# A change to a kernel

A Trainium2 kernel in raw Bass. Each change is traced through the code before it is run; then its result is given, and at the end why.

## The inputs

From the reference program:

~~~python
kernel_name = 'mk_prb_d2_jaxref_r8_1f216a'
~~~

The reference program's inputs, by name, type and shape:

~~~text
L0_attn_x: float32 [8, 512, 128]
L0_attn_Wq: float32 [128, 128]
L0_attn_Wk: float32 [128, 128]
L0_attn_Wv: float32 [128, 128]
L0_attn_Wproj: float32 [128, 128]
L0_attn_lambda_q1: float32 [4]
L0_attn_lambda_k1: float32 [4]
L0_attn_lambda_q2: float32 [4]
L0_attn_lambda_k2: float32 [4]
L0_ffn_weight: float32 [128, 128]
L0_ffn_bias: float32 [128]
L1_attn_Wq: float32 [128, 128]
L1_attn_Wk: float32 [128, 128]
L1_attn_Wv: float32 [128, 128]
L1_attn_Wo: float32 [128, 128]
L1_attn_bo: float32 [128]
L1_ffn_Wqkv: float32 [6, 128, 3072]
L1_ffn_q_scale: float32 [6, 64]
L1_ffn_k_scale: float32 [6, 64]
L1_ffn_Wo: float32 [6, 1024, 128]
L1_ffn_ln_g: float32 [6, 128]
L1_ffn_ln_b: float32 [6, 128]
L1_ffn_W1: float32 [6, 128, 682]
L1_ffn_b1: float32 [6, 682]
L1_ffn_W2: float32 [6, 341, 128]
L1_ffn_b2: float32 [6, 128]
~~~

## The kernel

This version passes the check below. Parts that the changes do not touch are left out, as marked.

~~~python
from contextlib import ExitStack
import numpy as np
import concourse.bass as bass
from concourse import mybir
F32 = mybir.dt.float32
BF16 = mybir.dt.bfloat16
ALU = mybir.AluOpType
ACT = mybir.ActivationFunctionType
AX = mybir.AxisListType
P = 128
D = 128
B = 8
T = 512
NT = T // P
SLOTS = NT + 1
NEG = -1e30
H = 16
HD = D // H
# ... lines 19 to 24 stand in the diff
WIN = 32
DI = int(D * 4 * 2 / 3)
DCH = 3
DLAST = DI - 2 * P
LAMBDA_INIT = 0.8 - 0.6 * float(np.exp(-0.3 * 1))
MAGIC = 1.5 * 2.0 ** 23
PAIRS = B // 2
C_ID, C_SH, C_ED, C_BAND, C_TRI, C_PREV = 0, 128, 256, 384, 512, 640
C_ROT = 672
C_XP = C_ROT + 2 * NT * HD
C_ALL = C_XP + 4 * NT * DH
def constants():
    c = np.zeros((P, C_ALL), np.float32)
    i = np.arange(P)
    c[:, C_ID:C_ID + P] = np.eye(P)
# ... lines 40 to 49 left out
    rot = np.stack([np.concatenate([np.cos(a), np.cos(a)], -1),
                    np.concatenate([np.sin(a), -np.sin(a)], -1)], 1)
    c[:, C_ROT:C_XP] = rot.reshape(P, -1)
    half = np.arange(0, DH, 2)
# ... lines 54 to 60 left out
def program(nc, x, consts, wqkv0, wproj0, wff0, rows0, wqkv1, wo1, wqkv, wo, qkscale, w1, w2, cols, b2, out):
    with ExitStack() as outer:
        def sb(name, shape, dt=F32, ctx=outer):
            return ctx.enter_context(nc.sbuf_tensor(name, shape, dt))
        PS = outer.enter_context(nc.psum_tensor("PS", [P, 8, 512], F32))
        CT = sb("CT", [P, C_ALL])
        ident = CT[:, C_ID:C_ID + P]
        identb = sb("identb", [P, P], BF16)
# ... lines 69 to 71 left out
        nhalf = sb("nhalf", [P, 128])
        X1 = sb("X1", [P, B * NT, D])
        XL = sb("XL", [P, B, SLOTS, D])
        I32 = mybir.dt.int32
        def rsqrt(link, y, v, t):
            link(nc.vector.tensor_scalar(y.bitcast(I32), v.bitcast(I32), -0.5, float(0x5F3759DF), ALU.mult, ALU.add))
            for _ in range(3):
                link(nc.vector.tensor_tensor(t, y, y, ALU.mult))
                link(nc.vector.scalar_tensor_tensor(out=t, in0=t, scalar=-0.5, in1=v, op0=ALU.mult, op1=ALU.mult))
                link(nc.vector.scalar_tensor_tensor(out=y, in0=t, scalar=1.5, in1=y, op0=ALU.add, op1=ALU.mult))
# ... lines 82 to 86 left out
        def phase(ctx):
            mine = used[:]
            used.clear()
            def clear():
                with nc.Block() as block:
                    @block.gpsimd
                    def _(pool):
                        for s in mine:
                            pool.sem_clear(s)
# ... lines 96 to 122 stand in the diff
                    act.wait_ge(s_cen, b + 1)
# ... lines 124 to 134 stand in the diff
            WP0 = sb("WP0", [P, D], F32, ctx)
            WF0 = sb("WF0", [P, D], F32, ctx)
            WFT = sb("WFT", [P, D], F32, ctx)
            W1q = sb("W1q", [P, 3 * D], F32, ctx)
            WO1 = sb("WO1", [P, D], F32, ctx)
# ... lines 140 to 162 stand in the diff
            qa = sb("qa", [P, NT * D], F32, ctx)
            qb = sb("qb", [P, NT * D], F32, ctx)
            qc = sb("qc", [P, NT * D], F32, ctx)
            qs = sb("qs", [P, 2, 16], F32, ctx)
            with ExitStack() as c2:
                def sem(name):
                    return scoped(c2, name)
# ... lines 170 to 176 stand in the diff
                    xv = x.rearrange("b (t p) d -> p b t d", p=P)
                    for b in range(B):
                        sp.dma_start(X0[:, b * NT:b * NT + NT, :], xv[:, b]).then_inc(s_ld[b], 16)
                    for dst, src in ((CT, consts), (W0, wqkv0), (WP0, wproj0), (WF0, wff0), (ROWS, rows0), (W1q, wqkv1), (WO1, wo1)):
                        sp.dma_start(dst[:, :], src).then_inc(s_cst, 16)
                    sp.wait_ge(s_cst, 7 * 16)
# ... lines 183 to 195 stand in the diff
                    return scoped(c2, name)
                s_lam = sem("lambda_chain")
                s_exp = sem("lambda_exp")
                block = phase(c2)
                @block.vector
                def _(dve):
                    dve.tensor_copy(identb[:, :], ident)
# ... lines 203 to 205 left out
                    dve.tensor_tensor(qa[:, 0:8], lamv[:, 0:8], lamv[:, 8:16], ALU.mult).then_inc(s_lam, 1)
                    dve.wait_ge(s_lam, 1)
                    dve.tensor_reduce(lam[:, 0:2], qa[:, 0:8].rearrange("p (a c) -> p a c", a=2), AX.X, ALU.add).then_inc(s_lam, 1)
                    dve.wait_ge(s_exp, 1)
                    dve.tensor_tensor(lam[:, 4:5], lam[:, 3:4], lam[:, 2:3], ALU.subtract).then_inc(s_lam, 1)
                    dve.wait_ge(s_lam, 3)
                    dve.tensor_scalar(lam[:, 5:6], lam[:, 4:5], -LAMBDA_INIT, None, ALU.add).then_inc(s_lam, 1)
                @block.scalar
                def _(act):
                    act.wait_ge(s_lam, 2)
                    act.activation(lam[:, 2:4], lam[:, 0:2], ACT.Exp).then_inc(s_exp, 1)
            nlam = lam[:, 5:6]
            def fake_quant(link, src, dst, nblk):
# ... lines 219 to 222 left out
                wide = lambda t: t.unsqueeze(2).to_broadcast([P, nblk, 32])
# ... lines 224 to 242 left out
            with ExitStack() as c2:
                def sem(name):
                    return scoped(c2, name)
                s_ch, s_wt = sem("wquant_chain"), sem("wquant_transposed")
                block = phase(c2)
                @block.vector
                def _(dve):
                    n = [0]
                    def link(ins):
                        n[0] += 1
                        ins.then_inc(s_ch, 1)
                        dve.wait_ge(s_ch, n[0])
                    link(fake_quant(link, WF0[:, :], WF0[:, :], 4))
                    dve.wait_ge(s_wt, 1)
                    dve.tensor_copy(WFT[:, :], PS[:, 0, 0:P])
                @block.tensor
                def _(pe):
                    pe.wait_ge(s_ch, NQ)
                    pe.transpose(PS[:, 0, 0:P], WF0[:, :], ident).then_inc(s_wt, 1)
            def attention(first):
                with ExitStack() as c2:
# ... lines 264 to 273 stand in the diff
                    wqkv_, wo_, bias_ = (W0, WP0, bias0) if first else (W1q, WO1, bias1)
# ... lines 275 to 283 stand in the diff
                        return (0, T, 2 * T, T + 3 * P)[jt], jt * P
                    @block.gpsimd
                    def _(pool):
                        pool.memset(nhalf[:, 127:128], -0.5).then_inc(s_bt, 1)
# ... lines 288 to 305 stand in the diff
                                ins = pe.transpose(PS[:, 0, t * P:t * P + P], xs[:, t, :], ident)
                            ins.then_inc(s_xT, 1)
                            pe.wait_ge(s_xTr, b + 1)
                            for t in range(NT):
# ... lines 310 to 337 stand in the diff
                                    base = 3 * (h % 2)
# ... lines 339 to 384 stand in the diff
                            pe.wait_ge(s_ye, b + 1)
                            if first:
                                pe.wait_ge(s_xe, b + 1)
                            for t in range(NT):
                                o = PS[:, 2, t * P:t * P + P]
                                if first:
                                    pe.matmul(o, xdT[:, t * P:t * P + P], WFT[:, :], start=True, stop=False)
                                ins = pe.matmul(o, YT[:, t * P:t * P + P], wo_[:, :], start=not first, stop=True)
                            ins.then_inc(s_pr, 1)
                    @block.scalar
                    def _(act):
                        with act.Fori(0, B) as b:
                            act.wait_ge(s_xT, b + 1)
                            act.activation(xT[:, :], PS[:, 0, :], ACT.Copy).then_inc(s_xTr, 1)
# ... lines 399 to 427 stand in the diff
                            act.wait_ge(s_yt, b + 1)
                            act.activation(YT[:, :], PS[:, 0, :], ACT.Copy).then_inc(s_ye, 1)
                    @block.vector
                    def _(dve):
                        with dve.Fori(0, B) as b:
                            n = [0]
                            def link(ins):
# ... lines 435 to 518 stand in the diff
        with ExitStack() as ctx:
            XM = sb("XM", [P, B, SLOTS, D], F32, ctx)
# ... lines 521 to 534 left out
            A = two("ls_a", [P, 2 * INNER])
# ... lines 536 to 542 left out
            Y = [a[:, 0:INNER] for a in A]
# ... lines 544 to 547 left out
            rc = two("ls_rc", [P, H])
            st = two("ls_st", [P, NT])
            def sem(name):
                return scoped(ctx, name)
            def sems(name):
                return [scoped(ctx, f"{name}{s}") for s in range(2)]
            w_attn, w_ffn = sem("attn_weights"), sem("ffn_weights")
            free_attn, free_ffn = sem("attn_weights_free"), sem("ffn_weights_free")
            s_tab = sem("tables")
            s_xl, s_xm = sems("stream_new"), sems("stream_mid")
            s_sh, s_xu, s_xlo, s_xt, s_xe = sems("shifted"), sems("xs_upper"), sems("xs_lower"), sems("xs_transposed"), sems("xsT_sbuf")
            s_qk, s_sq, s_qn = sems("qk"), sems("squares_qk"), sems("qk_normal")
            s_v, s_ve, s_a, s_b, s_rot = sems("v"), sems("v_sbuf"), sems("cos_term"), sems("sin_term"), sems("rotated")
            s_qt, s_qe, s_kt, s_ke = sems("lq_transposed"), sems("lqT_sbuf"), sems("lk_transposed"), sems("lkT_sbuf")
            s_sp, s_spe, s_so, s_sub = sems("prev_scores"), sems("prev_sbuf"), sems("own_scores"), sems("less_max")
            s_pe, s_p, s_pp, s_pt, s_pte = sems("prev_exp"), sems("own_exp"), sems("prev_expT"), sems("expT"), sems("expT_sbuf")
            s_o, s_vp, s_yn, s_yt, s_ye, s_w = sems("weighted"), sems("prev_v"), sems("out_normal"), sems("out_T"), sems("outT_sbuf"), sems("attn_out")
# ... lines 565 to 571 left out
            block = phase(ctx)
            def bank(s, i, n=1):
# ... lines 574 to 576 left out
            def _(sp):
# ... lines 578 to 589 left out
            def _(pool):
                pool.memset(nhalf[:, 0:1], -0.5).then_inc(free_attn, 1)
                pool.memset(nhalf[:, 1:2], -0.5).then_inc(free_ffn, 1)
# ... lines 593 to 600 left out
                with pool.Fori(0, DEPTH) as l:
# ... lines 602 to 610 left out
                    with pool.Fori(0, PAIRS) as p:
                        m = l * PAIRS + p + 1
                        for s in range(2):
                            pool.wait_ge(s_xl[s], (l + 1) * PAIRS)
                            pool.wait_ge(s_xm[s], m * NT - NT + 1)
                            pool.tensor_copy(xs[s][:, :, 0:D // 2], XL[:, p + s * PAIRS, 1:SLOTS, 0:D // 2]).then_inc(s_xlo[s], 1)
# ... lines 617 to 830 left out
                        def link(s, ins):
                            k[s] += 1
                            ins.then_inc(ch[s], 1)
                            dve.wait_ge(ch[s], l * NB + p * NA + k[s])
# ... lines 835 to 892 left out
                        def link(s, ins):
                            k[s] += 1
                            ins.then_inc(ch[s], 1)
                            dve.wait_ge(ch[s], l * NB + p * NF + PAIRS * NA + k[s])
# ... lines 897 to 928 left out
            def _(dve):
                for b in range(B):
                    o = X1[:, b * NT:b * NT + NT, :]
                    dve.tensor_tensor(o, o, XL[:, b, 1:SLOTS, :], ALU.add).then_inc(s_f, 1)
            @block.sync
            def _(sp):
                ov = out.rearrange("b (t p) d -> p b t d", p=P)
                for b in range(B):
                    sp.wait_ge(s_f, b + 1)
                    sp.dma_start(ov[:, b], X1[:, b * NT:b * NT + NT, :]).then_inc(s_o, 16)
                sp.wait_ge(s_o, 16 * B)
# ... lines 940 to 947 left out
    qk = np.concatenate([a[lf + "q_scale"], a[lf + "k_scale"]], 1)
# ... lines 949 to 970 left out
~~~

## The check

Each version is built for the chip and then run in the instruction-level simulator with its race detector on. The run must end, and the outputs must be finite and agree with the reference within bounds. A version can fail by a data race, a semaphore race, a deadlock, NaN or inf, wrong values, a read of memory that it has not written, or a refusal by the build. The simulator fills memory that was never written with NaN and refuses most reads of bytes that still belong to an earlier tile.

## Change 1, to the kernel above

~~~diff
--- before.py
+++ after.py
@@ -19,6 +19,11 @@
 HV0 = 2 * HD
 NV0 = H // 2
 PAD = 32
+GH = P // PAD
+NG = H // GH
+PTN = 2 * GH
+KS = 9 * HD
+MROW = 96
 DEPTH = 6
 DH = 64
 INNER = H * DH
@@ -96,27 +101,36 @@
             ctx.callback(clear)
             return ctx.enter_context(nc.Block())
         def normalise_rows(block, src, sem, sums, sqs, loaded=None):
-            s_sum, s_cen, s_sq, s_var, s_pow, s_ch = sem
+            s_sum, s_cen, s_sq, s_ch = sem
+            mean, var, inv, tmp = (sums[:, i] for i in range(4))
             @block.vector
             def _(dve):
+                n = [0]
+                def link(ins):
+                    n[0] += 1
+                    ins.then_inc(s_ch, 1)
+                    dve.wait_ge(s_ch, n[0])
+                wide = lambda z: z.unsqueeze(2).to_broadcast([P, NT, D])
                 for b in range(B):
                     s = src[:, b * NT:b * NT + NT, :]
-                    o = XL[:, b, 1:SLOTS, :]
                     if loaded is not None:
                         dve.wait_ge(loaded[b], 16)
-                    dve.tensor_reduce(sums[:, b, :], s, AX.X, ALU.add).then_inc(s_ch, 1)
-                    dve.wait_ge(s_ch, 2 * b + 1)
-                    dve.tensor_scalar(sums[:, b, :], sums[:, b, :], -1.0 / D, None, ALU.mult).then_inc(s_ch, 1)
-                    dve.wait_ge(s_ch, 2 * b + 2)
-                    dve.tensor_tensor(o, s, sums[:, b, :].unsqueeze(2).to_broadcast([P, NT, D]), ALU.add).then_inc(s_cen, 1)
+                    link(dve.tensor_reduce(mean[:, b, :], s, AX.X, ALU.add))
+                    link(dve.tensor_scalar(mean[:, b, :], mean[:, b, :], -1.0 / D, None, ALU.mult))
+                    dve.tensor_tensor(XL[:, b, 1:SLOTS, :], s, wide(mean[:, b, :]), ALU.add).then_inc(s_cen, 1)
+                    if b:
+                        dve.wait_ge(s_sq, b)
+                        dve.tensor_reduce(var[:, b - 1, :], sqs[:, (b - 1) % 2, :, :], AX.X, ALU.add).then_inc(s_sum, 1)
+                dve.wait_ge(s_sq, B)
+                link(dve.tensor_reduce(var[:, B - 1, :], sqs[:, (B - 1) % 2, :, :], AX.X, ALU.add))
+                dve.wait_ge(s_sum, B - 1)
+                flat = lambda z: z.rearrange("p b t -> p (b t)")
+                link(dve.tensor_scalar(flat(var), flat(var), 1.0 / D, 1e-5, ALU.mult, ALU.add))
+                rsqrt(link, flat(inv), flat(var), flat(tmp))
+                dve.wait_ge(s_cen, B)
                 for b in range(B):
-                    dve.wait_ge(s_sq, b + 1)
-                    dve.tensor_reduce(sums[:, b, :], sqs[:, b % 2, :, :], AX.X, ALU.add).then_inc(s_sum, 1)
-                    dve.wait_ge(s_sum, b + 1)
-                    dve.tensor_scalar(sums[:, b, :], sums[:, b, :], 1.0 / D, 1e-5, ALU.mult, ALU.add).then_inc(s_var, 1)
-                    dve.wait_ge(s_pow, b + 1)
                     o = XL[:, b, 1:SLOTS, :]
-                    dve.tensor_tensor(o, o, sums[:, b, :].unsqueeze(2).to_broadcast([P, NT, D]), ALU.mult)
+                    dve.tensor_tensor(o, o, wide(inv[:, b, :]), ALU.mult)
             @block.scalar
             def _(act):
                 for b in range(B):
@@ -124,11 +138,6 @@
                     if b >= 2:
                         act.wait_ge(s_sum, b - 1)
                     act.activation(sqs[:, b % 2, :, :], XL[:, b, 1:SLOTS, :], ACT.Square).then_inc(s_sq, 1)
-            @block.gpsimd
-            def _(pool):
-                for b in range(B):
-                    pool.wait_ge(s_var, b + 1)
-                    pool.tensor_tensor(sums[:, b, :], sums[:, b, :], nhalf[:, 0:NT], ALU.pow).then_inc(s_pow, 1)
         with ExitStack() as ctx:
             X0 = sb("X0", [P, B * NT, D], F32, ctx)
             W0 = sb("W0", [P, 3 * D], F32, ctx)
@@ -140,23 +149,30 @@
             ROWS = sb("ROWS", [P, 2 * D + 16], F32, ctx)
             bias0, bias1, lamv = ROWS[:, 0:D], ROWS[:, D:2 * D], ROWS[:, 2 * D:]
             lam = sb("lam", [P, 8], F32, ctx)
-            sums = sb("sums", [P, B, NT], F32, ctx)
-            sqs = sb("sqs", [P, 2, NT, D], F32, ctx)
+            sums = sb("sums", [P, 4, B, NT], F32, ctx)
             xs = sb("xs", [P, NT, D], F32, ctx)
             xT = sb("xT", [P, T], F32, ctx)
-            sq = sb("sq", [P, NT, 2 * D], F32, ctx)
-            qn = sb("qn", [P, NT, 2 * D], F32, ctx)
-            ra = sb("ra", [P, NT, 2 * D], F32, ctx)
-            rms = sb("rms", [P, NT, 2 * H], F32, ctx)
-            QP = sb("QP", [P, NT, 2, H, PAD], F32, ctx)
-            QT = sb("QT", [P, 4, T], F32, ctx)
-            KT = sb("KT", [P, 4, T], F32, ctx)
-            V1 = sb("V1", [P, NT, NV0, HV0 + 1], F32, ctx)
-            V2 = sb("V2", [P, NT, H, HD + 1], F32, ctx)
-            PT = sb("PT", [P, 2, NT * T], F32, ctx)
+            rms = sb("rms", [P, 3, NT, 2 * H], F32, ctx)
+            SP = sb("SP", [P, 2, NT, H, 3, HD], BF16, ctx)
+            QT = sb("QT", [P, H, T], BF16, ctx)
+            KT = sb("KT", [P, H, T], BF16, ctx)
+            mxs = sb("mxs", [P, NT, GH], F32, ctx)
+            MXS = sb("MXS", [P, NT, GH, PAD], BF16, ctx)
+            MXT = sb("MXT", [P, T], BF16, ctx)
+            ONE = sb("ONE", [P, T], BF16, ctx)
+            V1 = sb("V1", [P, NT, NV0, PAD], F32, ctx)
+            V2 = sb("V2", [P, NT, H, PAD], F32, ctx)
+            PT = sb("PT", [P, PTN, NT * T], F32, ctx)
+            half = NT * T // 2
+            sq, ra = (PT[:, 0, i * half:(i + 1) * half].rearrange("p (t c) -> p t c", t=NT) for i in range(2))
+            qn = PT[:, 1, 0:half].rearrange("p (t c) -> p t c", t=NT)
+            PK = PT[:, 2:5, :].rearrange("p a n -> p (a n)")[:, 0:NT * H * KS].bitcast(BF16)
+            PK = PK.rearrange("p (a n k) -> p a n k", a=2, k=KS)
+            sqs = PT[:, 1, half:].rearrange("p (a t d) -> p a t d", a=2, t=NT)
+            OT = sb("OT", [P, T], F32, ctx)
             Y = sb("Y", [P, NT, D], F32, ctx)
-            yt = sb("yt", [P, NT, 4, HV0], F32, ctx)
-            rec = sb("rec", [P, 2, NT, 4], F32, ctx)
+            yt = sb("yt", [P, NT, GH, HV0], F32, ctx)
+            rec = sb("rec", [P, 2, NT, GH], F32, ctx)
             YT = sb("YT", [P, T], F32, ctx)
             xd = sb("xd", [P, NT, D], F32, ctx)
             xdT = sb("xdT", [P, T], F32, ctx)
@@ -170,7 +186,7 @@
                 s_ld = [sem(f"x_loaded{b}") for b in range(B)]
                 s_cst = sem("constants_loaded")
                 s_mem = sem("memsets_done")
-                names = [sem(n) for n in ("ln0_sum", "ln0_centred", "ln0_sq", "ln0_var", "ln0_pow", "ln0_chain")]
+                names = [sem(n) for n in ("ln0_sum", "ln0_centred", "ln0_sq", "ln0_chain")]
                 block = phase(c2)
                 @block.sync
                 def _(sp):
@@ -183,13 +199,19 @@
                 @block.gpsimd
                 def _(pool):
                     pool.memset(nhalf[:, :], -0.5).then_inc(s_mem, 1)
-                    pool.memset(QP[:, :, :, :, :], 0.0).then_inc(s_mem, 1)
-                    pool.memset(V1[:, :, :, :], 1.0).then_inc(s_mem, 1)
-                    pool.memset(V2[:, :, :, :], 1.0).then_inc(s_mem, 1)
+                    pool.memset(QT[:, :, :], 0.0).then_inc(s_mem, 1)
+                    pool.memset(KT[:, :, :], 0.0).then_inc(s_mem, 1)
+                    pool.memset(MXS[:, :, :, :], 0.0).then_inc(s_mem, 1)
+                    pool.memset(ONE[:, :], 1.0).then_inc(s_mem, 1)
+                    pool.memset(V1[:, :, :, :], 0.0).then_inc(s_mem, 1)
+                    pool.memset(V2[:, :, :, :], 0.0).then_inc(s_mem, 1)
                     for b in range(B):
                         pool.memset(XL[:, b, 0, :], 0.0).then_inc(s_mem, 1)
-                    pool.wait_ge(s_mem, 4 + B)
-                    pool.memset(QP[:, :, 1, :, HD:HD + 1], 1.0)
+                    pool.wait_ge(s_mem, 7 + B)
+                    pool.memset(KT[MROW:MROW + 3, :, :], 1.0).then_inc(s_mem, 1)
+                    pool.wait_ge(s_mem, 8 + B)
+                    pool.memset(V1[:, :, :, HV0:HV0 + 1], 1.0)
+                    pool.memset(V2[:, :, :, HD:HD + 1], 1.0)
                 normalise_rows(block, X0, names, sums, sqs, s_ld)
             with ExitStack() as c2:
                 def sem(name):
@@ -264,10 +286,13 @@
                     def sem(name):
                         return scoped(c2, f"a{0 if first else 1}_{name}")
                     s_xs, s_xT, s_xTr, s_qkv = sem("xs"), sem("xT"), sem("xT_sbuf"), sem("qkv")
-                    s_sq, s_ms, s_r, s_qp, s_ch = sem("squares"), sem("meansq"), sem("rms"), sem("qk_padded"), sem("dve_chain")
-                    s_qt, s_kt, s_qe, s_ke = sem("q_transposed"), sem("k_transposed"), sem("qT_sbuf"), sem("kT_sbuf")
-                    s_mp, s_mx, s_mxd, s_q2, s_q2e = sem("max_scores"), sem("max_taken"), sem("max_all"), sem("q_transposed2"), sem("qT2_sbuf")
-                    s_sc, s_ex, s_y, s_yn = sem("scores"), sem("exps"), sem("values_summed"), sem("heads_done")
+                    s_sq, s_spl, s_ch = sem("squares"), sem("parts"), sem("dve_chain")
+                    s_qp, s_kp = sem("q_repeated"), sem("k_repeated")
+                    s_qt, s_qe, s_ke = sem("qk_transposed"), sem("qT_sbuf"), sem("kT_sbuf")
+                    s_mp, s_mx, s_ms = sem("max_scores"), sem("max_taken"), sem("max_parts")
+                    s_mt, s_me, s_mc = sem("max_transposed"), sem("max_sbuf"), sem("max_rows")
+                    s_sc, s_ex, s_pv, s_pve = sem("scores"), sem("exps"), sem("values_summed"), sem("sums_sbuf")
+                    s_yg, s_yn = sem("group_transposed"), sem("group_normal")
                     s_yt, s_ye, s_xd, s_xt, s_xe = sem("y_transposed"), sem("yT_sbuf"), sem("xd"), sem("xd_transposed"), sem("xdT_sbuf")
                     s_pr, s_bt = sem("projected"), sem("batch_done")
                     block = phase(c2)
@@ -275,9 +300,9 @@
                     hv = HV0 if first else HD
                     V = V1 if first else V2
                     scale = float(HD) ** -0.5
-                    K = HD if first else HD + 1
-                    NC = 48 if first else 15
-                    GH = 4
+                    LAG = 0 if first else 1
+                    STEPS = NG + LAG + 2
+                    NC = 43 if first else 29
                     def keys(jt):
                         if not first:
                             return jt * T, 0
@@ -288,18 +313,14 @@
                         with pool.Fori(0, B) as b:
                             pool.wait_ge(s_bt, b + 1)
                             pool.tensor_copy(xs[:, :, :], XL[:, b, 1:SLOTS, :]).then_inc(s_xs, 1)
-                            if first:
-                                pool.wait_ge(s_ms, b + 1)
-                                pool.tensor_tensor(rms[:, :, :], rms[:, :, :],
-                                                   nhalf[:, :].rearrange("p (t h) -> p t h", t=NT), ALU.pow).then_inc(s_r, 1)
+                            if not first:
+                                for g in range(NG):
+                                    pool.wait_ge(s_me, b * NG + g + 1)
+                                    for i in range(GH):
+                                        pool.tensor_tensor(QT[MROW:MROW + 3, GH * g + i, :], MXT[PAD * i:PAD * i + 3, :],
+                                                           ONE[PAD * i:PAD * i + 3, :], ALU.mult).then_inc(s_mc, 1)
                     @block.tensor
                     def _(pe):
-                        def transposes(which, done, bank):
-                            for g in range(4):
-                                for t in range(NT):
-                                    ins = pe.transpose(PS[:, bank + g, t * P:t * P + P],
-                                                       QP[:, t, which, 4 * g:4 * g + 4, :].rearrange("p h k -> p (h k)"), ident)
-                            ins.then_inc(done, 1)
                         with pe.Fori(0, B) as b:
                             pe.wait_ge(s_xs, b + 1)
                             for t in range(NT):
@@ -310,28 +331,28 @@
                                 ins = pe.matmul(PS[:, t, 0:3 * D], xT[:, t * P:t * P + P], wqkv_[:, :], start=True, stop=True)
                             ins.then_inc(s_qkv, 1)
                             pe.wait_ge(s_qp, b + 1)
-                            transposes(0, s_qt, 0)
-                            transposes(1, s_kt, 4)
-                            pe.wait_ge(s_qe, b + 1)
-                            pe.wait_ge(s_ke, b + 1)
-                            if not first:
-                                for h in range(H):
-                                    g, r = h // 4, PAD * (h % 4)
-                                    for a in range(2):
-                                        m = 2 * h + a
-                                        if m >= 2:
-                                            pe.wait_ge(s_mx, b * 2 * H + m - 1)
-                                        for i in range(2):
-                                            it = 2 * a + i
-                                            ins = pe.matmul(PS[:, 2 * (m % 2) + i, :], QT[r:r + HD, g, it * P:it * P + P],
-                                                            KT[r:r + HD, g, :], start=True, stop=True)
-                                        ins.then_inc(s_mp, 1)
-                                pe.wait_ge(s_mx, (b + 1) * 2 * H)
-                                transposes(0, s_q2, 0)
-                                pe.wait_ge(s_q2e, b + 1)
+                            pe.wait_ge(s_kp, b + 1)
+                            for i in range(H // 2):
+                                if i >= 2:
+                                    pe.wait_ge(s_qe, b * (H // 2) + i - 1)
+                                    pe.wait_ge(s_ke, b * (H // 2) + i - 1)
+                                for a in range(2):
+                                    for j in range(2):
+                                        h = 2 * i + j
+                                        for t in range(NT):
+                                            ins = pe.matmul(PS[0:KS, 4 * (i % 2) + 2 * a + j, t * P:t * P + P],
+                                                            PK[:, a, t * H + h, :], identb[:, :], start=True, stop=True)
+                                ins.then_inc(s_qt, 1)
+                            pe.wait_ge(s_qe, (b + 1) * (H // 2))
+                            pe.wait_ge(s_ke, (b + 1) * (H // 2))
+                            def maxima(h):
+                                for it in range(NT):
+                                    m = NT * h + it
+                                    if m >= 2:
+                                        pe.wait_ge(s_mx, b * H * NT + m - 1)
+                                    pe.matmul(PS[:, m % 2, :], QT[0:KS, h, it * P:it * P + P], KT[0:KS, h, :],
+                                              start=True, stop=True).then_inc(s_mp, 1)
                             def scores(h):
-                                g, r = h // 4, PAD * (h % 4)
-                                q, k = QT[r:r + K, g, :], KT[r:r + K, g, :]
                                 if first:
                                     if h >= 2:
                                         pe.wait_ge(s_ex, b * H + h - 1)
@@ -339,46 +360,65 @@
                                     for jt in range(NT):
                                         n = T - jt * P
                                         o = PS[:, base + (0, 1, 2, 1)[jt], (0, 0, 0, 3 * P)[jt]:]
-                                        pe.matmul(o[:, 0:n], k[:, jt * P:jt * P + P], q[:, jt * P:T], start=True, stop=False)
+                                        pe.matmul(o[:, 0:n], KT[0:KS, h, jt * P:jt * P + P], QT[0:KS, h, jt * P:T], start=True, stop=False)
                                         ins = pe.matmul(o[:, 0:P], identb[:, :], trib[:, :], start=False, stop=True)
                                     ins.then_inc(s_sc, 1)
                                 else:
+                                    pe.wait_ge(s_mc, b * H + h + 1)
                                     for a in range(2):
                                         m = 2 * h + a
                                         if m >= 2:
                                             pe.wait_ge(s_ex, b * 2 * H + m - 1)
                                         for i in range(2):
                                             jt = 2 * a + i
-                                            ins = pe.matmul(PS[:, 2 * (m % 2) + i, :], k[:, jt * P:jt * P + P], q, start=True, stop=True)
+                                            ins = pe.matmul(PS[:, 2 + 2 * (m % 2) + i, :], KT[:, h, jt * P:jt * P + P], QT[:, h, :],
+                                                            start=True, stop=True)
                                         ins.then_inc(s_sc, 1)
-                            def values(h):
-                                if first:
-                                    pe.wait_ge(s_ex, b * H + h + 1)
-                                else:
-                                    pe.wait_ge(s_ex, b * 2 * H + 2 * h + 2)
-                                gr = h // GH
-                                if h % GH == 0 and gr >= 2:
-                                    pe.wait_ge(s_yn, b * (H // GH) + gr - 1)
-                                o = PS[:, 6 + gr % 2, 0:NT * GH * (hv + 1)].rearrange("p (t h e) -> p t h e", t=NT, h=GH)
-                                for it in range(NT):
-                                    last = it if first else NT - 1
-                                    for jt in range(last + 1):
-                                        at, q0 = keys(jt)
-                                        at += it * P - q0
-                                        ins = pe.matmul(o[:, it, h % GH, :], PT[:, h % 2, at:at + P], V[:, jt, h % NV0 if first else h, :],
-                                                        start=(jt == 0), stop=(jt == last))
-                                ins.then_inc(s_y, 1)
-                            scores(0)
-                            for h in range(H):
-                                if h + 1 < H:
-                                    scores(h + 1)
-                                values(h)
+                            def values(g, jt):
+                                if jt == 0:
+                                    pe.wait_ge(s_ex, (b * H + GH * (g + 1)) * (1 if first else 2))
+                                    if g:
+                                        pe.wait_ge(s_pve, b * NG + g)
+                                for i in range(GH):
+                                    h = GH * g + i
+                                    at, q0 = keys(jt)
+                                    ins = pe.matmul(PS[PAD * i:PAD * i + PAD, 6, q0:T], V[:, jt, h % NV0 if first else h, :],
+                                                    PT[:, h % PTN, at:at + T - q0], start=(jt == 0), stop=(jt == NT - 1),
+                                                    skip_group_check=True)
+                                if jt == NT - 1:
+                                    ins.then_inc(s_pv, 1)
+                            for st in range(STEPS):
+                                gm, ge, gv, gy = st, st - LAG, st - LAG - 1, st - LAG - 2
+                                if LAG and 0 <= gm - 1 < NG:
+                                    pe.wait_ge(s_ms, b * NG + gm)
+                                    if gy - 1 >= 0:
+                                        pe.wait_ge(s_yn, b * NG + gy)
+                                    for t in range(NT):
+                                        ins = pe.matmul(PS[:, 7, t * P:t * P + P], MXS[:, t, :, :].rearrange("p h k -> p (h k)"), identb[:, :],
+                                                        start=True, stop=True)
+                                    ins.then_inc(s_mt, 1)
+                                for k in range(GH):
+                                    if LAG and gm < NG:
+                                        maxima(GH * gm + k)
+                                    if k == 0 and 0 <= gy < NG:
+                                        pe.wait_ge(s_pve, b * NG + gy + 1)
+                                        if LAG and gm - 1 < NG:
+                                            pe.wait_ge(s_me, b * NG + gm)
+                                        elif gy:
+                                            pe.wait_ge(s_yn, b * NG + gy)
+                                        for t in range(NT):
+                                            ins = pe.transpose(PS[:, 7, t * P:t * P + P], OT[:, t * P:t * P + P], ident)
+                                        ins.then_inc(s_yg, 1)
+                                    if 0 <= ge < NG:
+                                        scores(GH * ge + k)
+                                    if 0 <= gv < NG:
+                                        values(gv, k)
                             if first:
                                 pe.wait_ge(s_xd, b + 1)
                                 for t in range(NT):
                                     ins = pe.transpose(PS[:, 1, t * P:t * P + P], xd[:, t, :], ident)
                                 ins.then_inc(s_xt, 1)
-                            pe.wait_ge(s_yn, (b + 1) * (H // GH))
+                            pe.wait_ge(s_yn, (b + 1) * NG)
                             for t in range(NT):
                                 ins = pe.transpose(PS[:, 0, t * P:t * P + P], Y[:, t, :], ident)
                             ins.then_inc(s_yt, 1)
@@ -399,29 +439,46 @@
                             if first:
                                 act.wait_ge(s_qkv, b + 1)
                                 act.activation(sq[:, :, :], PS[:, 0:NT, 0:2 * D], ACT.Square).then_inc(s_sq, 1)
-                            act.wait_ge(s_qt, b + 1)
-                            act.activation(QT[:, :, :], PS[:, 0:4, :], ACT.Copy).then_inc(s_qe, 1)
-                            if not first:
-                                act.wait_ge(s_q2, b + 1)
-                                act.activation(QT[:, :, :], PS[:, 0:4, :], ACT.Copy).then_inc(s_q2e, 1)
-                            for h in range(H):
-                                if first:
-                                    act.wait_ge(s_sc, b * H + h + 1)
-                                    if h >= 2:
-                                        act.wait_ge(s_y, b * H + h - 1)
-                                    n = 10 * P
-                                    act.activation(PT[:, h % 2, 0:n],
-                                                   PS[:, 3 * (h % 2):3 * (h % 2) + 3, :].rearrange("p k n -> p (k n)")[:, 0:n],
-                                                   ACT.Exp, scale=scale).then_inc(s_ex, 1)
-                                else:
-                                    if h >= 2:
-                                        act.wait_ge(s_y, b * H + h - 1)
-                                    for a in range(2):
-                                        m = 2 * h + a
-                                        act.wait_ge(s_sc, b * 2 * H + m + 1)
-                                        act.activation(PT[:, h % 2, a * 2 * T:(a + 1) * 2 * T],
-                                                       PS[:, 2 * (m % 2):2 * (m % 2) + 2, :].rearrange("p k n -> p (k n)"),
-                                                       ACT.Exp, scale=scale).then_inc(s_ex, 1)
+                            act.wait_ge(s_spl, b + 1)
+                            act.activation(PK[:, 0].rearrange("p n (r k) -> p n r k", r=3),
+                                           SP[:, 0].rearrange("p t h c e -> p (t h) (c e)").unsqueeze(2).to_broadcast([P, NT * H, 3, 3 * HD]),
+                                           ACT.Copy).then_inc(s_qp, 1)
+                            for i in range(H // 2):
+                                act.wait_ge(s_qt, b * H + 2 * i + 1)
+                                b0 = 4 * (i % 2)
+                                act.activation(QT[0:KS, 2 * i:2 * i + 2, :], PS[0:KS, b0:b0 + 2, :], ACT.Copy).then_inc(s_qe, 1)
+                            def sums_out(g):
+                                act.wait_ge(s_pv, b * NG + g + 1)
+                                if g:
+                                    act.wait_ge(s_yg, b * NG + g)
+                                act.activation(OT[:, :], PS[:, 6, :], ACT.Copy).then_inc(s_pve, 1)
+                            for st in range(STEPS):
+                                gm, ge = st - 1, st - LAG
+                                if LAG and 0 <= gm < NG:
+                                    act.wait_ge(s_mt, b * NG + gm + 1)
+                                    if gm:
+                                        act.wait_ge(s_mc, b * H + GH * gm)
+                                    act.activation(MXT[:, :], PS[:, 7, :], ACT.Copy).then_inc(s_me, 1)
+                                if 0 <= ge < NG:
+                                    for k in range(GH):
+                                        h = GH * ge + k
+                                        if ge >= 2 and k == 0:
+                                            act.wait_ge(s_pv, b * NG + ge - 1)
+                                        if first:
+                                            act.wait_ge(s_sc, b * H + h + 1)
+                                            n = 10 * P
+                                            act.activation(PT[:, h % PTN, 0:n],
+                                                           PS[:, 3 * (h % 2):3 * (h % 2) + 3, :].rearrange("p k n -> p (k n)")[:, 0:n],
+                                                           ACT.Exp, scale=scale).then_inc(s_ex, 1)
+                                        else:
+                                            for a in range(2):
+                                                m = 2 * h + a
+                                                act.wait_ge(s_sc, b * 2 * H + m + 1)
+                                                act.activation(PT[:, h % PTN, a * 2 * T:(a + 1) * 2 * T],
+                                                               PS[:, 2 + 2 * (m % 2):4 + 2 * (m % 2), :].rearrange("p k n -> p (k n)"),
+                                                               ACT.Exp, scale=scale).then_inc(s_ex, 1)
+                                if 0 <= ge - 1 < NG:
+                                    sums_out(ge - 1)
                             if first:
                                 act.wait_ge(s_xt, b + 1)
                                 act.activation(xdT[:, :], PS[:, 1, :], ACT.Copy).then_inc(s_xe, 1)
@@ -435,84 +492,102 @@
                                 n[0] += 1
                                 ins.then_inc(s_ch, 1)
                                 dve.wait_ge(s_ch, b * NC + n[0])
+                            def parts(src, rest, to):
+                                for i in range(3):
+                                    for k, r in enumerate(rest):
+                                        ins = nc.vector.tensor_copy(to(i, k), r if i else src[k])
+                                    if i < 2:
+                                        link(ins)
+                                        for k, r in enumerate(rest):
+                                            ins = nc.vector.tensor_tensor(r, r if i else src[k], to(i, k), ALU.subtract)
+                                        link(ins)
+                                return ins
                             dve.wait_ge(s_qkv, b + 1)
                             qk = PS[:, 0:NT, 0:2 * D].rearrange("p t (h e) -> p t h e", e=HD)
                             v = PS[:, 0:NT, 2 * D:3 * D].rearrange("p t (h e) -> p t h e", e=hv)
-                            heads = QP[:, :, :, :, 0:HD].rearrange("p t a h e -> p t (a h) e")
+                            split = lambda i, a: SP[:, a, :, :, i, :]
                             if first:
                                 dve.wait_ge(s_sq, b + 1)
                             for t in range(NT):
                                 nc.vector.tensor_copy(V[:, t, :, 0:hv], v[:, t])
+                            q4 = qn[:, :, :].rearrange("p t (h e) -> p t h e", e=HD)
                             if first:
-                                link(nc.vector.tensor_reduce(rms[:, :, :], sq[:, :, :].rearrange("p t (h e) -> p t h e", e=HD), AX.X, ALU.add))
-                                nc.vector.tensor_scalar(rms[:, :, :], rms[:, :, :], 1.0 / HD, float(np.finfo(np.float32).eps),
-                                                        ALU.mult, ALU.add).then_inc(s_ms, 1)
-                                dve.wait_ge(s_r, b + 1)
-                                for t in range(NT):
-                                    q_ = qn[:, t, :].rearrange("p (h e) -> p h e", e=HD)
-                                    link(nc.vector.tensor_tensor(q_, qk[:, t], rms[:, t, :].unsqueeze(2).to_broadcast([P, 2 * H, HD]), ALU.mult))
+                                link(nc.vector.tensor_reduce(rms[:, 0, :, :], sq[:, :, :].rearrange("p t (h e) -> p t h e", e=HD), AX.X, ALU.add))
+                                link(nc.vector.tensor_scalar(rms[:, 0, :, :], rms[:, 0, :, :], 1.0 / HD, float(np.finfo(np.float32).eps),
+                                                             ALU.mult, ALU.add))
+                                rsqrt(link, rms[:, 1, :, :], rms[:, 0, :, :], rms[:, 2, :, :])
+                                link(nc.vector.tensor_tensor(q4, qk, rms[:, 1, :, :].unsqueeze(3).to_broadcast([P, NT, 2 * H, HD]), ALU.mult))
                                 rot = CT[:, C_ROT:C_XP].rearrange("p (a t e) -> p a t e", a=2, t=NT)
-                                for t in range(NT):
-                                    q_ = qn[:, t, :].rearrange("p (h e) -> p h e", e=HD)
-                                    a_ = ra[:, t, :].rearrange("p (h e) -> p h e", e=HD)
-                                    o_ = QP[:, t, :, :, 0:HD].rearrange("p a h e -> p (a h) e")
-                                    half = HD // 2
-                                    wide = lambda z, e: z.unsqueeze(1).to_broadcast([P, 2 * H, e])
-                                    nc.vector.tensor_tensor(a_[:, :, 0:half], q_[:, :, half:HD], wide(rot[:, 1, t, 0:half], half), ALU.mult)
-                                    link(nc.vector.tensor_tensor(a_[:, :, half:HD], q_[:, :, 0:half], wide(rot[:, 1, t, half:HD], half), ALU.mult))
-                                    link(nc.vector.tensor_tensor(q_, q_, wide(rot[:, 0, t, :], HD), ALU.mult))
-                                    ins = nc.vector.tensor_tensor(o_, q_, a_, ALU.add)
-                            else:
-                                for t in range(NT):
-                                    ins = nc.vector.tensor_copy(QP[:, t, :, :, 0:HD].rearrange("p a h e -> p (a h) e"), qk[:, t])
-                            ins.then_inc(s_qp, 1)
-                            dve.wait_ge(s_kt, b + 1)
-                            nc.vector.tensor_copy(KT[:, :, :], PS[:, 4:8, :]).then_inc(s_ke, 1)
+                                a4 = ra[:, :, :].rearrange("p t (h e) -> p t h e", e=HD)
+                                half = HD // 2
+                                wide = lambda z, e: z.unsqueeze(2).to_broadcast([P, NT, 2 * H, e])
+                                nc.vector.tensor_tensor(a4[:, :, :, 0:half], q4[:, :, :, half:HD], wide(rot[:, 1, :, 0:half], half), ALU.mult)
+                                link(nc.vector.tensor_tensor(a4[:, :, :, half:HD], q4[:, :, :, 0:half], wide(rot[:, 1, :, half:HD], half), ALU.mult))
+                                link(nc.vector.tensor_tensor(q4, q4, wide(rot[:, 0, :, :], HD), ALU.mult))
+                                link(nc.vector.tensor_tensor(q4, q4, a4, ALU.add))
+                            both = lambda z: [z[:, :, a * H:(a + 1) * H, :] for a in range(2)]
+                            parts(both(q4 if first else qk), both(q4), split).then_inc(s_spl, 1)
+                            dve.wait_ge(s_spl, b + 1)
+                            for c in range(3):
+                                ins = nc.vector.tensor_copy(PK[:, 1, :, 3 * HD * c:3 * HD * (c + 1)].rearrange("p n (r e) -> p n r e", r=3),
+                                                            SP[:, 1, :, :, c, :].rearrange("p t h e -> p (t h) e").unsqueeze(2)
+                                                            .to_broadcast([P, NT * H, 3, HD]))
+                            ins.then_inc(s_kp, 1)
+                            for i in range(H // 2):
+                                dve.wait_ge(s_qt, b * H + 2 * i + 2)
+                                b0 = 4 * (i % 2) + 2
+                                nc.vector.tensor_copy(KT[0:KS, 2 * i:2 * i + 2, :], PS[0:KS, b0:b0 + 2, :]).then_inc(s_ke, 1)
                             if first:
                                 fake_quant(link, xs[:, :, :].rearrange("p t d -> p (t d)"),
                                            xd[:, :, :].rearrange("p t d -> p (t d)"), 16).then_inc(s_xd, 1)
-                            else:
-                                for h in range(H):
-                                    for a in range(2):
-                                        m = 2 * h + a
-                                        dve.wait_ge(s_mp, b * 2 * H + m + 1)
-                                        for i in range(2):
-                                            ins = nc.vector.tensor_reduce(QP[:, 2 * a + i, 0, h, HD:HD + 1], PS[:, 2 * (m % 2) + i, :],
-                                                                          AX.X, ALU.max, negate=True)
-                                        ins.then_inc(s_mx, 1)
-                            for gr in range(H // GH):
-                                dve.wait_ge(s_y, b * H + GH * (gr + 1))
-                                o = PS[:, 6 + gr % 2, 0:NT * GH * (hv + 1)].rearrange("p (t h e) -> p t h e", t=NT, h=GH)
-                                den, rc = o[:, :, :, hv], rec[:, gr % 2, :, :]
+                            def outputs(g):
+                                dve.wait_ge(s_yg, b * NG + g + 1)
+                                o = PS[:, 7, :].rearrange("p (t h e) -> p t h e", t=NT, h=GH)
+                                den, rc = o[:, :, :, hv], rec[:, g % 2, :, :]
                                 if not first:
                                     link(nc.vector.tensor_scalar(rc, den, 1e-8, None, ALU.add))
                                     den = rc
                                 link(nc.vector.reciprocal(rc, den))
-                                h0 = GH * gr if not first else GH * (gr % 2)
-                                for t in range(NT):
-                                    yo = Y[:, t, h0 * hv:(h0 + GH) * hv].rearrange("p (h e) -> p h e", e=hv)
-                                    rw = rc[:, t, :].unsqueeze(2).to_broadcast([P, GH, hv])
-                                    if first and gr >= 2:
-                                        link(nc.vector.tensor_tensor(yt[:, t, :, :], o[:, t, :, 0:hv], rw, ALU.mult))
-                                        ins = nc.vector.scalar_tensor_tensor(out=yo, in0=yt[:, t, :, :], scalar=nlam, in1=yo,
-                                                                             op0=ALU.mult, op1=ALU.add)
-                                    else:
-                                        ins = nc.vector.tensor_tensor(yo, o[:, t, :, 0:hv], rw, ALU.mult)
+                                h0 = GH * g if not first else GH * (g % 2)
+                                yo = Y[:, :, h0 * hv:(h0 + GH) * hv].rearrange("p t (h e) -> p t h e", e=hv)
+                                rw = rc.unsqueeze(3).to_broadcast([P, NT, GH, hv])
+                                if first and g >= 2:
+                                    link(nc.vector.tensor_tensor(yt[:, :, :, :], o[:, :, :, 0:hv], rw, ALU.mult))
+                                    ins = nc.vector.scalar_tensor_tensor(out=yo, in0=yt[:, :, :, :], scalar=nlam, in1=yo,
+                                                                         op0=ALU.mult, op1=ALU.add)
+                                else:
+                                    ins = nc.vector.tensor_tensor(yo, o[:, :, :, 0:hv], rw, ALU.mult)
                                 ins.then_inc(s_yn, 1)
+                            for st in range(STEPS):
+                                gm, gy = st, st - LAG - 2
+                                for k in range(GH):
+                                    if LAG and gm < NG:
+                                        h = GH * gm + k
+                                        for it in range(NT):
+                                            m = NT * h + it
+                                            dve.wait_ge(s_mp, b * H * NT + m + 1)
+                                            nc.vector.tensor_reduce(mxs[:, it, k:k + 1], PS[:, m % 2, :], AX.X, ALU.max, negate=True).then_inc(s_mx, 1)
+                                    if k == 1 and 0 <= gy < NG:
+                                        outputs(gy)
+                                if LAG and gm < NG:
+                                    dve.wait_ge(s_mx, (b * H + GH * (gm + 1)) * NT)
+                                    if gm:
+                                        dve.wait_ge(s_mt, b * NG + gm)
+                                    parts([mxs[:, :, :]], [mxs[:, :, :]], lambda i, k: MXS[:, :, :, i]).then_inc(s_ms, 1)
+                                    dve.wait_ge(s_ms, b * NG + gm + 1)
                             src = X0 if first else X1
                             dve.wait_ge(s_pr, b + 1)
-                            for t in range(NT):
-                                link(nc.vector.tensor_tensor(qn[:, 0, 0:D], PS[:, 2, t * P:t * P + P], bias_, ALU.add))
-                                ins = nc.vector.tensor_tensor(X1[:, b * NT + t, :], src[:, b * NT + t, :], qn[:, 0, 0:D], ALU.add)
-                                if t < NT - 1:
-                                    link(ins)
-                            ins.then_inc(s_bt, 1)
+                            pr = qn[:, 0:2, :].rearrange("p a (t d) -> p (a t) d", d=D)
+                            link(nc.vector.tensor_tensor(pr, PS[:, 2, :].rearrange("p (t d) -> p t d", d=D),
+                                                         bias_.unsqueeze(1).to_broadcast([P, NT, D]), ALU.add))
+                            tiles = lambda z: z[:, :, :].rearrange("p (b t) d -> p b t d", b=B)[:, b]
+                            nc.vector.tensor_tensor(tiles(X1), tiles(src), pr, ALU.add).then_inc(s_bt, 1)
                             assert n[0] == NC, n[0]
             attention(True)
             with ExitStack() as c2:
                 def sem(name):
                     return scoped(c2, name)
-                names = [sem(n) for n in ("ln1_sum", "ln1_centred", "ln1_sq", "ln1_var", "ln1_pow", "ln1_chain")]
+                names = [sem(n) for n in ("ln1_sum", "ln1_centred", "ln1_sq", "ln1_chain")]
                 block = phase(c2)
                 normalise_rows(block, X1, names, sums, sqs)
             attention(False)
~~~

### Trace

1. Hunks in order.
 - Constants: H=16, HD=8, so GH=4, NG=4, PTN=8, KS=72, MROW=96.
 - `normalise_rows`: four semaphores; `sums` gains four planes (mean, var, inv, tmp); `rsqrt` replaces Pool's `pow`.
 - Allocations: SP, QT, KT, MXS, MXT, ONE in bf16; V1, V2 padded to 32; PT of 8 slots; sq, ra, qn, PK, sqs become views of PT.
 - Memsets: QT, KT, MXS, ONE, V1, V2, then KT rows 96-98 and the ones columns.
 - `attention`: new semaphores, NC 43/29, LAG, STEPS; Pool writes QT rows 96-98; PE, ACT and DVE loops are rewritten over banks 0-7. The ln1 names shrink.

2. Space, in bytes per partition.
 - Outer: CT 7040, identb 256, nhalf 512, X1 16384, XL 20480 = 44672.
 - X0 and the weights 21504; ROWS 1088; lam 32; sums 512; xs, xT 4096; rms 1536; SP 6144: 79584.
 - QT, KT 32768; mxs 64; MXS, MXT, ONE 3072; V1 4096; V2 8192: 127776.
 - PT 65536; OT, Y 4096; yt 1024; rec 128; YT, xd, xdT 6144; qa, qb, qc 6144; qs 128: 210976.
 - The Trainium skill gives about 208 KiB usable. The margin is about 1,800. `trib` is allocated in an unseen line, 256 if [P,P] bf16. Lines 69-71 are left out, so this remains a residual risk rather than a finding.

3. Do the PT views fit? sq, ra and qn are 1024 floats each. PK takes 4·16·72 = 4608 floats of the 6144 in slots 2-4, or 9216 bf16 = 2·64·72. sqs is 2·4·128 = 1024 in slot 1's upper half. All match.

4. Normalisation. DVE at b=1 waits `s_sq` 1, then reduces var[0]. ACT at b=2 waits `s_sum` 1 before reusing sqs[0]. At b=7 ACT waits 6, supplied at DVE's b=6. After the loop DVE waits `s_sq` 8, reduces var[7] with a link, and waits `s_sum` 7. The in-place multiply of XL follows ACT's last read through `s_sq`. No cycle appears, and every mean/var read has a link or semaphore behind it.

5. Memsets. Seven increments plus B slots give 7+B; the KT ones wait for that. The ones columns wait for 8+B. QT and KT rows 72-95 and 99-127 stay zero, so the full-height `KT[:, h, ...]`, `QT[:, h, :]` reads meet written bytes. MXS pads are zero, and ONE is written before the attention block.

6. Link counts. First: 2 + 10 for rsqrt + 1 + 3 = 16; parts 4; outputs 4 + 2; pr 1: 27 without `fake_quant`. The old code had 13+12+7 = 32 against 48, so `fake_quant` holds 16, and 27+16 = 43. Second: 4 + 8 + 16 + 1 = 29. Both asserts hold.

7. Split arithmetic. PK[:,0] repeats (q0 q1 q2) three times; PK[:,1] puts k_c three times at 24c. The 72-row product is the sum over all nine pairs. `parts` links copy before subtract and subtract before the next copy. In `parts`, the subtract of the second attention reads one PSUM input, `qk`, and one SBUF input, which is within the rule of one PSUM tensor input.

8. Transposed q, k. For each i, `s_qt` rises twice; ACT waits b·16+2i+1, DVE b·16+2i+2. Banks 4(i%2)+0..1 go to ACT, +2..3 to DVE. At i=2 PE waits 1 on both; at i=7 it waits 6. Banks 0-3 still holding qkv are covered by `s_qp` and `s_kp`, and DVE's V copies precede `s_kp`.

9. Do the PT views collide with exps? Exps start after `s_sc`, which follows PE's waits for all `s_qe` and `s_ke`; by then DVE has passed `s_spl`, so qn, ra and sq are dead, and PE has consumed PK in issue order. At batch end `pr` in slot 1 is written after `s_pr`, behind all values matmuls. Next batch's sq is behind `s_qkv`. Ordered.

10. First attention, STEPS=6.
 - st=0: scores 0-3; head h waits `s_ex` h-1 from h=2.
 - st=1: scores 4-7 with values(0,0..3); values(0,0) waits `s_ex` 4. ACT finishes exps 4-7, then waits `s_pv` 1 and writes OT.
 - st=2: PE waits `s_pve` 1 and transposes OT into bank 7; ACT's group 2 waits `s_pv` 1 before slot 0 is reused.
 - st=4: values(3); ACT's `sums_out(3)` waits `s_pv` 4 and `s_yg` 3, the latter raised at the same step's k=0.
 - st=5: transposes group 3 after `s_yn` 3. No cycle.

11. Values accumulate in bank 6. `start=(jt == 0)` on four heads at partitions 0, 32, 64, 96: does one clear another's bits? The skill's PSUM page says the zero region is the bank times the quadrants written, and each output is exactly one quadrant. jt=0 covers all 512 columns, later jt accumulate on q0:T. Slots at 0, 512, 1024, 896 with widths 512, 384, 256, 128 fill 1280 columns. Correct sums.

12. Second attention, STEPS=7.
 - st=0: maxima 0-3 alternate banks 0, 1. DVE builds MXS.
 - st=1: PE waits `s_ms` 1, writes bank 7, `s_mt` 1; ACT copies MXT, Pool writes four heads, and scores(0) waits `s_mc` 1.
 - st=2: is bank 7 overwritten before ACT read it? PE passed `s_mc` 4 in scores(3), which lies after `s_me` 1. No.
 - st=3: OT transposes wait `s_me` 3; DVE's outputs(0) come after its head 13 reductions, and PE's maxima(13) needs none of outputs(0).
 - st=4: the max transpose waits `s_yn` 1, then OT waits `s_me` 4.
 - st=5: waits `s_yn` 2. st=6: waits `s_yn` 3. No deadlock.

13. Buffers there: MXS reuse waits `s_mt`; MXT reuse waits `s_mc` 4·gm; scores use banks 2-5, values 6. The rows hold three parts of -max, multiplied by KT's ones, so exp sees score minus max. Pool touches only SBUF, and its two inputs share a start partition.

14. Outputs: bank 7 as (t, h, 32), denominator at column hv, where V holds ones. `scalar_tensor_tensor` now has three free dimensions; yo merges to two, and the skill does not say what limit applies to this op. The 3-D tensor_tensor forms match the stated three-pattern layout. `pr` is linked before X1 reads it.

15. Weighing: every traced wait is met and every reuse has an ordering. The riskiest new access is the set of PT views under exps, closed by `pe.wait_ge(s_ke, (b + 1) * (H // 2))`. The residual risks are the narrow SBUF margin and an operand rule at the build. The forecast is a pass.

Verdict before the run: it passes the check (chance of passing: 77 in 100).

### Result

The version deadlocked.

~~~text
DeadlockException: Deadlock detected!
simulate(): machine quiescent with 39 timeline(s) still parked — deadlock:
  core 0 I-1125: parked on SemWait { wait: SyncWait { sync_type: semaphore, id: 127, ant_name: Some("a0_qk_transposed"), wait_mode: sem_ge_reg, wait_value: None, wait_reg: Some("DVE_tmp_1122") }, receive_overhead_ns: 7 }
  core 0 I-1284: parked on SemWait { wait: SyncWait { sync_type: semaphore, id: 97, ant_name: Some("barrier_Pool_Activation_PE_DVE_SP_release"), wait_mode: sem_ge_imm, wait_value: Some(1), wait_reg: None }, receive_overhead_ns: 0 }
  core 0 I-480: parked on SemWait { wait: SyncWait { sync_type: semaphore, id: 129, ant_name: Some("a0_kT_sbuf"), wait_mode: sem_ge_reg, wait_value: None, wait_reg: Some("PE_tmp_476") }, receive_overhead_ns: 29 }
~~~

## Trying a fix

In the first attention (names `a0_`), DVE is parked on `qk_transposed` (`s_qt`) and PE on `kT_sbuf` (`s_ke`); the rest of the 39 timelines are cut or are knock-on waits. `ins.then_inc(s_qt, 1)`, as the change places it, stands outside `for a in range(2)`, so it rises once per i, 8 per batch. ACT waits for `b * H + 2 * i + 1` and DVE for `+ 2`, which count 16. At b=0, PE's i=0, 1, 2 bring `s_qt` to 3. DVE has copied only i=0, so `s_ke` is 1, and its i=1 wants 4. PE at i=3 wants `s_ke` 2 before it can raise `s_qt` again: a cycle. A repair must signal after each a, the q pair and then the k pair. The waits already say this and let ACT begin before the k banks are written.

~~~diff
--- before.py
+++ after.py
@@ -343,5 +343,5 @@
                                             ins = pe.matmul(PS[0:KS, 4 * (i % 2) + 2 * a + j, t * P:t * P + P],
                                                             PK[:, a, t * H + h, :], identb[:, :], start=True, stop=True)
-                                ins.then_inc(s_qt, 1)
+                                    ins.then_inc(s_qt, 1)
                             pe.wait_ge(s_qe, (b + 1) * (H // 2))
                             pe.wait_ge(s_ke, (b + 1) * (H // 2))
~~~

Now `s_qt` reaches 2i+1 after the q banks and 2i+2 after the k banks, 16 per batch, so i=3 finds both copies of i=1 done. ACT reads banks 4(i%2) and the next while PE fills the two above, so no bank is shared. Link counts and space do not move. The later waits of both attentions balance on a recount; the remaining risk is a race or a numerical fault behind the first stop, since nothing beyond it has run. Chance of passing: 82 in 100.

The patched version passed the check.

The run confirms the cause: with the increment inside the `a` loop both attentions ran to the end and the outputs agreed with the reference; the patched version was not run on a chip. The patch cures the fault by supplying the increments that the waits count. It adds no wait and gives up no part of the change. The try's sentence that a repair must signal after each a is too strict: the increment could stay once per `i` if ACT and DVE both waited for `b * (H // 2) + i + 1` (not run); ACT would then start only after the k banks are written too.

## Why change 1 failed

The deciding rule is in the code: a wait for at least a count passes only if its producer can raise the semaphore that far without first needing work that the waiter issues behind that wait. Before the change `transposes(0, s_qt, 0)` and `transposes(1, s_kt, 4)` each raised a semaphore of their own once per batch, so no count was shared. A chip would hang too (not run): the Trainium skill's "Debugging Trainium Hangs" lists unsatisfiable semaphore waits as a cause.

The trace in hindsight. Step 8 went wrong: "For each i, `s_qt` rises twice". The code before the run raised it once per `i`, since the increment line was level with `for a in range(2):`; the figure agrees with the consumers' waits, not with that line.

The step also listed PE's `s_qe`/`s_ke` thresholds at i=2 and i=7 without running ACT and DVE against the producer's count. The first trip that could not go on, i=3, lies between the two.

Step 15's "every traced wait is met" falls with it. Steps 10 to 12 describe waits that the failing run did not reach; the patched version passed with those lines unchanged. Step 2's doubt about space is settled: the version was built and simulated.

To carry over. When one producer's semaphore feeds two consumers with interleaved thresholds such as `2 * i + 1` and `2 * i + 2`, count the increments from the indentation of the `then_inc` line and compare the total per batch with the last threshold, then run producer and consumers together for the first few trips.
